# A change to a kernel

A Trainium2 kernel in raw Bass. Each change is traced through the code before it is run; then its result is given, and at the end why.

## The inputs

The reference program's inputs, by name, type and shape:

~~~text
L0_attn_hidden_states: float32 [1, 1024, 512]
L0_attn_qkv_w: float32 [12288, 512]
L0_attn_out_w: float32 [512, 4096]
L0_attn_gate_w: float32 [4096, 512]
L0_attn_norm_w: float32 [4096]
L0_ffn_w1: float32 [1376, 512]
L0_ffn_w3: float32 [1376, 512]
L0_ffn_w2: float32 [512, 1376]
L0_ffn_lora_A1: float32 [16, 512]
L0_ffn_lora_B1: float32 [1376, 16]
L0_ffn_lora_A3: float32 [16, 512]
L0_ffn_lora_B3: float32 [1376, 16]
L0_ffn_lora_A2: float32 [16, 1376]
L0_ffn_lora_B2: float32 [512, 16]
L1_attn_w_qkv: float32 [1536, 512]
L1_attn_q_ln_w: float32 [512]
L1_attn_q_ln_b: float32 [512]
L1_attn_k_ln_w: float32 [512]
L1_attn_k_ln_b: float32 [512]
L1_attn_w_out: float32 [512, 512]
L1_ffn_inter_w: float32 [512, 2048]
L1_ffn_inter_b: float32 [2048]
L1_ffn_output_w: float32 [2048, 512]
L1_ffn_output_b: float32 [512]
~~~

## The kernel

This version passes the check below. Parts that the changes do not touch are left out, as marked.

~~~python
import concourse.bass as bass
from concourse import mybir
from contextlib import ExitStack
F32 = mybir.dt.float32
F32R = mybir.dt.float32r
BF16 = mybir.dt.bfloat16
ALU = mybir.AluOpType
ACT = mybir.ActivationFunctionType
AX = mybir.AxisListType
P = 128
T = 1024
NT = T // P
D = 512
KT = D // P
BANK = 512
EPS = 1e-5
H0, DH0 = 32, 128
G4 = 4
NG = H0 // G4
NC = T // P
CST = 2 * P + 2
# ... lines 22 to 30 left out
def split_hi(engine, hi, src):
    return engine.tensor_scalar(hi, src, 1.0, 0.0, ALU.mult, ALU.add)
def take_wait(nc, top, step):
    if not isinstance(step, int):
        nc.gpsimd.tensor_tensor(top["tick"][:, :], top["neg_half"][:, 0:1], top["neg_half"][:, 1:2], ALU.mult)
class Sems:
# ... lines 37 to 40 left out
        if name not in self._known:
            self._known[name] = self._nc.alloc_semaphore(name=f"{self._stage}_{name}")
        return self._known[name]
    def _clear(self):
# ... lines 45 to 88 stand in the diff
    return nc.tensor.matmul(out, w_lo, x_hi, start=False, stop=stop)
def stage_attention0(nc, top, x_dram, wqkgv, wout, cst_dram, normw_dram):
    ctx = ExitStack()
    with ctx:
        def sb(name, shape, dt=F32):
            return ctx.enter_context(nc.sbuf_tensor(f"a0_{name}", shape, dt))
        s = Sems(nc, ctx, "a0")
        ps = ctx.enter_context(nc.psum_tensor("a0_ps", [P, 8, BANK], F32))
        flat = ps[:, :, :].rearrange("p b c -> p (b c)")
# ... lines 98 to 100 left out
        xh_h, xh_l = sb("xh_h", [P, KT, T], F32R), sb("xh_l", [P, KT, T], F32R)
        raw = sb("raw", [P, W4 + 512])
        w_h, w_l = sb("w_h", [P, G4, W4], F32R), sb("w_l", [P, G4, W4], F32R)
        o_h, o_l = sb("o_h", [P, 2, 512], F32R), sb("o_l", [P, 2, 512], F32R)
        cst = sb("cst", [P, 2, CST])
        nw = sb("nw", [P, H0])
        nw_half = sb("nw_half", [P, H0])
        v_nat = sb("v_nat", [P, NT, G4 * DH0])
# ... lines 109 to 114 left out
        g_h, g_l = sb("g_h", [P, 2, T], F32R), sb("g_l", [P, 2, T], F32R)
        sq, sq_sum = sb("sq", [P, T]), sb("sq_sum", [P, T])
        ms = sb("ms", [P, NT])
        rms = sb("rms", [P, NT])
# ... lines 119 to 124 stand in the diff
        block = ctx.enter_context(nc.Block())
        PROJ = [0, 7, 10, 13]
        Q_UNIT, K_UNIT, G_UNIT = [0, 1, 0, 1], [1, 0, 1, 0], [0, 1, 0, 1]
# ... lines 128 to 146 stand in the diff
                load_out(g, j)
                if more or j < 2:
                    sp.wait_ge(s("state_done"), g * G4 + j + 1)
                    sp.dma_start(cst[:, j % 2, :], cst_dram[g + (j + 2) // G4, (j + 2) % G4]
                                 ).then_inc(s(f"cst_in{j % 2}"), 16)
            for j in range(G4):
                step(0, j, True)
            with sp.Fori(1, NG - 1) as g:
                for j in range(G4):
                    step(g, j, True)
            for j in range(G4):
                step(NG - 1, j, False)
            sp.wait_ge(s("attn_done"), H0)
            sp.dma_start(x_again[:, :, :], x_dram.rearrange("(t p) d -> p t d", p=P)).then_inc(s("x_again_in"), 16)
        @block.gpsimd
# ... lines 162 to 174 stand in the diff
                m = g * G4 + j
                pool.wait_ge(s("rawo_in"), 16 * m + 16)
                take_wait(nc, top, g)
                split_hi(nc.gpsimd, o_h[:, j % 2, :], raw[:, W4:W4 + 512]).then_inc(s("o_hi"), 1)
# ... lines 179 to 186 stand in the diff
                    split_weights(g + 1, j)
                pool.wait_ge(s("out_done"), 8 * g + (4 if j >= 2 else 0))
                split_out(g, j)
            for j in range(G4):
                step(0, j, True)
            with pool.Fori(1, NG - 1) as g:
                for j in range(G4):
                    step(g, j, True)
            for j in range(G4):
                step(NG - 1, j, False)
            pool.wait_ge(s("ms_ready"), 1)
            nc.gpsimd.tensor_tensor(rms[:, :], ms[:, :], top["neg_half"][:, 0:NT], ALU.pow
                                    ).then_inc(s("rms_ready"), 1)
        @block.scalar
        def _(act):
            ln_scalar(nc, act, s, b)
# ... lines 203 to 206 left out
            def step(g, j, first):
                n = g * G4 + j
                done = 16 * g + PROJ[j]
                act.wait_ge(s("proj_done"), done + 1)
                if not first:
                    act.wait_ge(s("scores_done"), n)
                    act.wait_ge(s("q_decayed"), n)
                nc.scalar.activation(qT[:, :], UNIT[Q_UNIT[j]], ACT.Silu).then_inc(s("q_ready"), 1)
                act.wait_ge(s("proj_done"), done + 2)
                nc.scalar.activation(kT[:, :], UNIT[K_UNIT[j]], ACT.Silu).then_inc(s("k_ready"), 1)
                if not first:
                    square(n)
                if j == 0:
                    for i in range(4):
                        act.wait_ge(s("proj_done"), done + 3 + i)
                        nc.scalar.activation(v_nat[:, 2 * i:2 * i + 2, :].rearrange("p a b -> p (a b)"),
                                             UNIT[i % 2], ACT.Silu).then_inc(s("v_ready"), 1)
                act.wait_ge(s("proj_done"), done + (7 if j == 0 else 3))
                if not first:
                    act.wait_ge(s("gated"), n)
                nc.scalar.activation(th[:, :], UNIT[G_UNIT[j]], ACT.Tanh, scale=0.5).then_inc(s("gate_ready"), 1)
            for j in range(G4):
                step(0, j, j == 0)
            with act.Fori(1, NG) as g:
                for j in range(G4):
                    step(g, j, False)
            square(H0)
        @block.vector
# ... lines 235 to 243 stand in the diff
            def states(n, jp):
                dve.wait_ge(s("updates_done"), n)
                nc.vector.tensor_copy(state[:, 0, :], TU[:, 0:P]).then_inc(s("state_step"), 1)
                for c in range(1, NC - 1):
                    dve.wait_ge(s("state_step"), (NC - 2) * (n - 1) + c)
                    nc.vector.scalar_tensor_tensor(
                        out=state[:, c, :], in0=state[:, c - 1, :], scalar=cst[:, jp % 2, CST - 1:CST],
                        in1=TU[:, c * P:(c + 1) * P], op0=ALU.mult, op1=ALU.add
                    ).then_inc(s("state_step" if c < NC - 2 else "state_done"), 1)
            def gate(n, jp, pairs):
                nwcol = nw_half[:, n - 1:n] if isinstance(n, int) else nw_half[:, bass.ds(n - 1, 1)]
                dve.wait_ge(s("gate_ready"), n)
                dve.wait_ge(s("squared"), n)
                nc.vector.scalar_tensor_tensor(out=gt[:, :], in0=th[:, :], scalar=1.0, in1=SC,
                                               op0=ALU.add, op1=ALU.mult).then_inc(s("gated"), 1)
                dve.wait_ge(s("sq_added"), n - 1)
                nc.vector.tensor_tensor(sq_sum[:, :], sq_sum[:, :], sq[:, :], ALU.add).then_inc(s("sq_added"), 1)
# ... lines 261 to 263 left out
                nc.vector.tensor_scalar(g_h[:, jp % 2, :], gt[:, :], nwcol, None, ALU.mult).then_inc(s("g_hi"), 1)
                dve.wait_ge(s("g_hi"), n)
                nc.vector.scalar_tensor_tensor(out=g_l[:, jp % 2, :], in0=gt[:, :], scalar=nwcol,
                                               in1=g_h[:, jp % 2, :], op0=ALU.mult, op1=ALU.subtract
                                               ).then_inc(s("g_ready"), 1)
            def add_out(pair):
                dve.wait_ge(s("out_added"), 4 * pair)
                for i in range(4):
                    dve.wait_ge(s("out_done"), 4 * pair + i + 1)
                    a = acc[:, 2 * i:2 * i + 2, :].rearrange("p a b -> p (a b)")
                    nc.vector.tensor_tensor(a, a, UNIT[(i + 1) % 2], ALU.add).then_inc(s("out_added"), 1)
            def step(g, j, first):
                n = g * G4 + j
                jp = (j - 1) % G4
                if not first:
# ... lines 279 to 281 left out
                dve.wait_ge(s(f"cst_in{j % 2}"), 32 * g + 16 * (j // 2) + 16)
                nc.vector.tensor_tensor(heads_of(qdT[:, :]), heads_of(qT[:, :]),
                                        cst[:, j % 2:j % 2 + 1, P:2 * P].to_broadcast([P, NC, P]), ALU.mult
                                        ).then_inc(s("q_decayed"), 1)
                if j == 2 or (j == 0 and not first):
                    add_out(2 * g - (j == 0))
                dve.wait_ge(s("keys_turned"), n + 1)
                nc.vector.tensor_scalar(k_nat[:, :, :].rearrange("p c d -> p (c d)"), TU,
                                        cst[:, j % 2, 2 * P:2 * P + 1], None, ALU.mult
                                        ).then_inc(s("k_nat_ready"), 1)
                dve.wait_ge(s("scores_done"), n + 1)
                nc.vector.tensor_tensor(sd[:, :, :], heads_of(SC),
                                        cst[:, j % 2:j % 2 + 1, 0:P].to_broadcast([P, NC, P]), ALU.mult
                                        ).then_inc(s("sd_ready"), 1)
            for j in range(G4):
                step(0, j, j == 0)
            with dve.Fori(1, NG) as g:
                for j in range(G4):
                    step(g, j, False)
            states(H0, G4 - 1)
            gate(H0, G4 - 1, None)
            add_out(2 * NG - 1)
            dve.wait_ge(s("sq_summed"), 1)
            nc.vector.tensor_scalar(ms[:, :], SC[:, 0:NT], 1.0 / (H0 * DH0), EPS, ALU.mult, ALU.add
# ... lines 306 to 309 left out
            for t in range(NT):
                nc.vector.scalar_tensor_tensor(out=x[:, t, :], in0=acc[:, t, :], scalar=rms[:, t:t + 1],
                                               in1=x_again[:, t, :], op0=ALU.mult, op1=ALU.add).then_inc(s("x_out"), 1)
            dve.wait_ge(s("x_out"), NT)
# ... lines 314 to 323 stand in the diff
                        last = mm3(nc, UNIT[unit][:, q], w_h[:, j, w], w_l[:, j, w], xh_h[:, k, q], xh_l[:, k, q],
                                   k == 0, k == KT - 1)
                last.then_inc(s("proj_done"), 1)
            def project_v(i):
                for a in range(2):
                    t = slice((2 * i + a) * P, (2 * i + a + 1) * P)
                    out = UNIT[i % 2][:, a * BANK:(a + 1) * BANK]
                    for k in range(KT):
                        last = mm3(nc, out, xh_h[:, k, t], xh_l[:, k, t], w_h[:, k, 3 * 512:], w_l[:, k, 3 * 512:],
                                   k == 0, k == KT - 1)
                last.then_inc(s("proj_done"), 1)
            def output(i):
                for a in range(2):
                    t = slice((2 * i + a) * P, (2 * i + a + 1) * P)
                    out = UNIT[(i + 1) % 2][:, a * BANK:(a + 1) * BANK]
# ... lines 339 to 353 left out
            def update(n, jp):
                pe.wait_ge(s("k_nat_ready"), n)
                for c in range(NC - 1):
                    last = nc.tensor.matmul(TU[:, c * P:(c + 1) * P], k_nat[:, c, :],
                                            v_nat[:, c, jp * DH0:(jp + 1) * DH0], start=True, stop=True)
                last.then_inc(s("updates_done"), 1)
            def attend(n, jp):
# ... lines 361 to 363 left out
                for c in range(NC):
                    q = slice(c * P, (c + 1) * P)
                    last = nc.tensor.matmul(SC[:, q], v_nat[:, c, jp * DH0:(jp + 1) * DH0], sd[:, c, :],
# ... lines 367 to 370 left out
            def score(n, first):
                pe.wait_ge(s("k_ready"), n + 1)
                if not first:
                    pe.wait_ge(s("state_done"), n)
                for c in range(NC):
                    q = slice(c * P, (c + 1) * P)
                    last = nc.tensor.transpose(TU[:, q], kT[:, q], ident[:, :])
                last.then_inc(s("keys_turned"), 1)
                if not first:
                    pe.wait_ge(s("gated"), n)
                for c in range(NC):
                    q = slice(c * P, (c + 1) * P)
                    last = nc.tensor.matmul(SC[:, q], kT[:, q], qT[:, q], start=True, stop=True)
                last.then_inc(s("scores_done"), 1)
# ... lines 385 to 391 stand in the diff
                    elif j == 1 and group0:
# ... lines 393 to 399 stand in the diff
                        pe.wait_ge(s("gate_ready"), n)
                    else:
                        pe.wait_ge(s("out_added"), 8 * g + (0 if j == 1 else 4))
                project(K_UNIT[j], j, 512)
                if not first:
                    attend(n, jp)
                if j == 0:
                    pe.wait_ge(s("w_ready"), n + G4)
# ... lines 408 to 418 left out
                project(G_UNIT[j], j, 1024)
                if j == 0 and not first:
# ... lines 421 to 423 left out
                score(n, first)
            for j in range(G4):
                step(0, j, j == 0, True)
            with pe.Fori(1, NG) as g:
                for j in range(G4):
                    step(g, j, False, False)
            update(H0, G4 - 1)
            attend(H0, G4 - 1)
# ... lines 432 to 438 left out
def stage_ffn0(nc, top, w1_dram, w3_dram, w2_dram, lora_a_dram, lora_b2_dram):
    ctx = ExitStack()
    with ctx:
        def sb(name, shape, dt=F32):
            return ctx.enter_context(nc.sbuf_tensor(f"f0_{name}", shape, dt))
        s = Sems(nc, ctx, "f0")
        ps = ctx.enter_context(nc.psum_tensor("f0_ps", [P, 8, BANK], F32))
        H1, H3, DELTA, OUT = ps[:, 0, :], ps[:, 1, :], ps[:, 2, :], 4
        xh_h, xh_l = sb("xh_h", [P, KT, T], F32R), sb("xh_l", [P, KT, T], F32R)
        WC = 512 + P
        raw = {w: sb(f"raw{w}", [P, WC]) for w in (1, 3, 2)}
        w_h = {w: sb(f"w{w}_h", [P, WC], F32R) for w in (1, 3, 2)}
        w_l = {w: sb(f"w{w}_l", [P, 512], F32R) for w in (1, 3, 2)}
        w2m = sb("w2m", [P, D])
        la = sb("la", [P, 2, KT, LR])
        la_h, la_l = sb("la_h", [P, 2, KT, LR], F32R), sb("la_l", [P, 2, KT, LR], F32R)
# ... lines 455 to 458 left out
        silu = sb("silu", [P, BANK])
        g = sb("g", [P, BANK])
        g_h, g_l = sb("g_h", [P, BANK], F32R), sb("g_l", [P, BANK], F32R)
        x = top["x"]
        b = dict(top, ps=ps, xh_h=xh_h, xh_l=xh_l, xn=sb("xn", [P, 2, D]))
        block = ctx.enter_context(nc.Block())
        LO = slice(32, 64)
        LO_S = slice(64, 96)
# ... lines 467 to 470 left out
        def _(sp):
# ... lines 472 to 476 left out
            for half in range(2):
                for w in (1, 2, 3):
                    load(w, 0, half * NF0)
                with sp.Fori(1, NF0) as f:
                    for w in (1, 2, 3):
# ... lines 482 to 487 stand in the diff
            pool.wait_ge(s("la_hi"), 1)
            nc.gpsimd.tensor_tensor(la_l[:, :, :, :].rearrange("p a b c -> p (a b c)"),
                                    la[:, :, :, :].rearrange("p a b c -> p (a b c)"),
                                    la_h[:, :, :, :].rearrange("p a b c -> p (a b c)"), ALU.subtract
                                    ).then_inc(s("la_split"), 1)
# ... lines 493 to 495 left out
            nc.gpsimd.tensor_tensor(b2_st[LO, :], b2[LO, :], b2_st[LO, :], ALU.subtract).then_inc(s("b2_split"), 1)
            pool.wait_ge(s("b2_split"), 1)
            def split(w, step):
                pool.wait_ge(s(f"raw{w}_in"), 16 * step + 16)
                pool.wait_ge(s(f"h{w}_done"), step)
                take_wait(nc, top, step)
                split_hi(nc.gpsimd, w_h[w][:, :], raw[w][:, :]).then_inc(s(f"w{w}_hi"), 1)
                pool.wait_ge(s(f"w{w}_hi"), step + 1)
                nc.gpsimd.tensor_tensor(w_h[w][LO_S, 512:WC], raw[w][LO_S, 512:WC], w_h[w][LO_S, 512:WC],
                                        ALU.subtract).then_inc(s(f"w{w}_lora"), 1)
                pool.wait_ge(s(f"w{w}_lora"), step + 1)
                nc.gpsimd.tensor_tensor(w_l[w][:, :], raw[w][:, 0:512], w_h[w][:, 0:512], ALU.subtract
                                        ).then_inc(s(f"w{w}_split"), 1)
            def split_a2(step):
# ... lines 510 to 512 left out
                split_hi(nc.gpsimd, w_h[2][:, 512:WC], raw[2][:, 512:WC]).then_inc(s("a2_hi"), 1)
                pool.wait_ge(s("a2_hi"), step + 1)
                nc.gpsimd.tensor_tensor(w_h[2][LO_S, 512:WC], raw[2][LO_S, 512:WC], w_h[2][LO_S, 512:WC],
                                        ALU.subtract).then_inc(s("a2_split"), 1)
                pool.wait_ge(s("a2_split"), step + 1)
            def split_w2(step):
                pool.wait_ge(s("w2_merged"), step + 1)
                pool.wait_ge(s("out_step"), step)
                take_wait(nc, top, step)
                split_hi(nc.gpsimd, w_h[2][:, 0:512], w2m[:, :]).then_inc(s("w2_hi"), 1)
# ... lines 523 to 531 stand in the diff
                split_w2(step)
                split(3, step + 1)
            turn(0)
            with pool.Fori(1, 2 * NF0 - 1) as step:
# ... lines 536 to 539 left out
        def _(act):
            ln_scalar(nc, act, s, b)
            for i in range(2):
                act.wait_ge(s("low_done"), i + 1)
                nc.scalar.activation(low[:, i, :], flat(ps[0:LR, 2 * i:2 * i + 2, :]), ACT.Copy, scale=LORA_SCALE
# ... lines 545 to 553 left out
        def _(dve):
            ln_vector(nc, dve, s, b)
            for i in range(2):
# ... lines 557 to 559 left out
                nc.vector.tensor_tensor(low_st[LO, i, :], low[LO, i, :], low_st[LO, i, :], ALU.subtract
                                        ).then_inc(s("low_split"), 1)
            def merge(step):
# ... lines 563 to 565 left out
                nc.vector.scalar_tensor_tensor(out=w2m[:, :], in0=DELTA, scalar=LORA_SCALE, in1=raw[2][:, 0:512],
                                               op0=ALU.mult, op1=ALU.add).then_inc(s("w2_merged"), 1)
            def product(step):
# ... lines 569 to 571 left out
                nc.vector.tensor_tensor(g[:, :], silu[:, :], H3, ALU.mult).then_inc(s("g_made"), 1)
# ... lines 573 to 575 left out
                nc.vector.tensor_tensor(g_l[:, :], g[:, :], g_h[:, :], ALU.subtract).then_inc(s("g_split"), 1)
            for half in range(2):
# ... lines 578 to 583 left out
                for i in range(4):
                    t = 4 * half + i
                    nc.vector.tensor_tensor(x[:, t, :], x[:, t, :], ps[:, OUT + i, :], ALU.add
                                            ).then_inc(s("out_added"), 1)
# ... lines 588 to 603 stand in the diff
                q = slice(half * BANK, (half + 1) * BANK)
                for k in range(KT):
                    c = slice(k * P, (k + 1) * P)
                    mm3(nc, bank, w_h[w][:, c], w_l[w][:, c], xh_h[:, k, q], xh_l[:, k, q], k == 0, False)
                nc.tensor.matmul(bank, w_h[w][0:LR, 512:WC], low_st[:, (w - 1) // 2, q], start=False, stop=True
                                 ).then_inc(s(f"h{w}_done"), 1)
            def out(start, stop, step):
                pe.wait_ge(s("g_split"), step)
                pe.wait_ge(s("w2_split"), step)
                for i in range(4):
                    t = slice(i * P, (i + 1) * P)
                    last = mm3(nc, ps[:, OUT + i, :], g_h[:, t], g_l[:, t], w_h[2][:, 0:512], w_l[2][:, :],
                               start, stop)
                last.then_inc(s("out_step"), 1)
            def step(n, half, out_start, out_stop):
# ... lines 619 to 621 left out
                if out_start is not None:
# ... lines 623 to 625 left out
                nc.tensor.matmul(DELTA, w_h[2][0:LR, 512:WC], b2_st[:, :], start=True, stop=True
# ... lines 627 to 639 left out
def stage_attention1(nc, top, a):
    ctx = ExitStack()
    with ctx:
        def sb(name, shape, dt=F32):
            return ctx.enter_context(nc.sbuf_tensor(f"a1_{name}", shape, dt))
# ... lines 645 to 651 left out
def attention1_qkv(nc, top, q2, k2, v1, w_dram, ln_dram):
    ctx = ExitStack()
    with ctx:
        def sb(name, shape, dt=F32):
            return ctx.enter_context(nc.sbuf_tensor(f"a1q_{name}", shape, dt))
        s = Sems(nc, ctx, "a1q")
        ps = ctx.enter_context(nc.psum_tensor("a1q_ps", [P, 8, BANK], F32))
        xh_h, xh_l = sb("xh_h", [P, KT, T], F32R), sb("xh_l", [P, KT, T], F32R)
        raw = sb("raw", [P, KT * D])
        w_h, w_l = sb("w_h", [P, 2, KT * D], F32R), sb("w_l", [P, 2, KT * D], F32R)
# ... lines 662 to 666 left out
        b = dict(top, ps=ps, xh_h=xh_h, xh_l=xh_l, xn=sb("xn", [P, 2, D]))
# ... lines 668 to 674 left out
        def _(sp):
            for c in range(3):
                if c:
                    sp.wait_ge(s("w_split"), c)
                sp.dma_start(raw[:, :], w_dram[c]).then_inc(s("raw_in"), 16)
# ... lines 680 to 683 left out
        def _(pool):
            def split(c):
                pool.wait_ge(s("raw_in"), 16 * c + 16)
                split_hi(nc.gpsimd, w_h[:, c % 2, :], raw[:, :]).then_inc(s("w_hi"), 1)
                pool.wait_ge(s("w_hi"), c + 1)
                nc.gpsimd.tensor_tensor(w_l[:, c % 2, :], raw[:, :], w_h[:, c % 2, :], ALU.subtract
                                        ).then_inc(s("w_split"), 1)
            def scale_shift(m):
                pool.wait_ge(s("normed"), m + 1)
                c, r = m // NT, m % R
                nc.gpsimd.tensor_tensor(cl[:, r, :], cl[:, r, :], wb[:, 2 * c, :], ALU.mult).then_inc(s("scaled"), 1)
# ... lines 695 to 702 stand in the diff
                if m < QK:
                    r = m % R
                    pool.wait_ge(s("stats"), m + 1)
                    nc.gpsimd.tensor_scalar(ve[:, r:r + 1], mv[:, r, 1:2], 1.0, EPS, ALU.mult, ALU.add
                                            ).then_inc(s("ve"), 1)
                    pool.wait_ge(s("ve"), m + 1)
                    nc.gpsimd.tensor_tensor(rs[:, r:r + 1], ve[:, r:r + 1], top["neg_half"][:, 0:1], ALU.pow
# ... lines 710 to 712 left out
                if m == NT + 1:
                    pool.wait_ge(s("proj_done"), NT)
                    split(2)
        @block.scalar
        def _(act):
            ln_scalar(nc, act, s, b)
            for m in range(QK):
                act.wait_ge(s("shifted"), m + 1)
                nc.scalar.copy(half(m, 0).bitcast(F32R), by_head(cl[:, m % R, :])).then_inc(s("hi"), 1)
        @block.vector
        def _(dve):
            nc.vector.memset(v1[:, :, :, DH1:DH1 + 1], 1.0).then_inc(s("ones"), 1)
            ln_vector(nc, dve, s, b)
            def normalise(m):
                r = m % R
                dve.wait_ge(s("rs"), m + 1)
                nc.vector.tensor_scalar(cl[:, r, :], cl[:, r, :], mv[:, r, 0:1], rs[:, r:r + 1],
                                        ALU.subtract, ALU.mult).then_inc(s("normed"), 1)
            def low_half(m):
                dve.wait_ge(s("hi"), m + 1)
                nc.vector.tensor_tensor(half(m, 1).bitcast(F32R), by_head(cl[:, m % R, :]), half(m, 0),
                                        ALU.subtract).then_inc(s("lo"), 1)
            for m in range(3 * NT):
                r = m % R
                dve.wait_ge(s("proj_done"), m + 1)
                if m < QK:
                    if m >= R:
                        dve.wait_ge(s("lo"), m - R + 1)
                    nc.vector.tensor_scalar(cl[:, r, :], ps[:, m % 8, :], CLIP, -CLIP, ALU.min, ALU.max
# ... lines 742 to 745 left out
                    nc.vector.bn_aggr(mv[:, r, :], st[:, r, :]).then_inc(s("stats"), 1)
                else:
                    nc.vector.tensor_scalar(v1[:, m % NT, :, 0:DH1], by_head(ps[:, m % 8, :]), CLIP, -CLIP,
# ... lines 749 to 752 left out
                    low_half(m - 3)
            dve.wait_ge(s("lo"), QK)
            dve.wait_ge(s("clipped"), 3 * NT)
# ... lines 756 to 764 stand in the diff
                    pe.wait_ge(s("clipped"), m - 7)
                for k in range(KT):
                    w = slice(k * D, (k + 1) * D)
                    last = mm3(nc, ps[:, m % 8, :], xh_h[:, k, t], xh_l[:, k, t], w_h[:, c % 2, w], w_l[:, c % 2, w],
                               k == 0, k == KT - 1)
# ... lines 770 to 774 left out
def attention1_heads(nc, top, q2, k2, v1, attn, a):
    ctx = ExitStack()
    with ctx:
        def sb(name, shape, dt=F32):
            return ctx.enter_context(nc.sbuf_tensor(f"a1h_{name}", shape, dt))
        s = Sems(nc, ctx, "a1h")
        ps = ctx.enter_context(nc.psum_tensor("a1h_ps", [P, 8, BANK], F32))
        two = lambda i: ps[:, i:i + 2, :].rearrange("p a b -> p (a b)")
        S = [two(0), two(2)]
        M = [ps[:, 4, :], ps[:, 5, :]]
        R = [ps[:, 0, :], ps[:, 2, :]]
# ... lines 786 to 790 left out
        KTs = [sb(f"KT{i}", [ROWS, T], F32R) for i in range(4)]
# ... lines 792 to 803 left out
        AUG = slice(QROW, ROWS)
        GROUPS = H1 // 4
        PIECES = [(t, 0, (t + 1) * P) for t in range(4)]
        for t in range(4, NT):
            PIECES += [(t, 0, BANK), (t, 1, (t - 3) * P)]
# ... lines 809 to 858 left out
        def _(act):
            act.wait_ge(s("const_in"), 48)
            nc.scalar.copy(mask[:, :, :], maskf[:, :, :]).then_inc(s("act_const"), 1)
            nc.scalar.copy(identb[:, :], ident[:, :]).then_inc(s("act_const"), 1)
            def stacks(pairs, e):
                act.wait_ge(s("turned"), 2 * pairs + 1)
                nc.scalar.copy(QT[e][0:QROW, :], S[0][0:QROW, :]).then_inc(s("stacks_first"), 1)
                act.wait_ge(s("turned"), 2 * pairs + 2)
                nc.scalar.copy(KTs[e][0:QROW, :], S[1][0:QROW, :]).then_inc(s("stacks_first"), 1)
# ... lines 868 to 873 left out
            def take_output(i):
# ... lines 875 to 877 left out
                nc.scalar.copy(osb[:, :], O).then_inc(s("o_taken"), 1)
# ... lines 879 to 895 left out
        def _(dve):
# ... lines 897 to 914 left out
            def sum_rows(i, half):
# ... lines 916 to 918 left out
                nc.vector.tensor_reduce(orow[:, 4 * half:4 * half + 4, :],
                                        R[half].rearrange("p (t c d) -> p t d c", t=4, c=4)[:, :, 0:V1, :],
                                        AX.X, ALU.add).then_inc(s("rows_summed"), 1)
            def scale_rows(i):
# ... lines 923 to 926 left out
                nc.vector.tensor_tensor(attn[:, :, cols], orow[:, :, 0:DH1], rsum[:, :, :].to_broadcast([P, NT, DH1]),
                                        ALU.mult).then_inc(s("rows_scaled"), 1)
# ... lines 929 to 971 left out
        def _(pe):
# ... lines 973 to 1044 left out
            def step(i, e, g, first=False, ahead=2, turning=True):
# ... lines 1046 to 1048 left out
                if e % 2 == 0 and turning:
# ... lines 1050 to 1052 left out
                    drained = [[(s(f"stacks_{n}"), 2 * pair + 3 + kt) for n in ("first", "second")] for kt in range(2)]
# ... lines 1054 to 1092 left out
def attention1_out(nc, top, attn, w_dram):
    ctx = ExitStack()
    with ctx:
        def sb(name, shape, dt=F32):
            return ctx.enter_context(nc.sbuf_tensor(f"a1o_{name}", shape, dt))
        s = Sems(nc, ctx, "a1o")
        ps = ctx.enter_context(nc.psum_tensor("a1o_ps", [P, 8, BANK], F32))
        t_h, t_l = sb("t_h", [P, KT, T], F32R), sb("t_l", [P, KT, T], F32R)
        raw = sb("raw", [P, KT * D])
        w_h, w_l = sb("w_h", [P, KT * D], F32R), sb("w_l", [P, KT * D], F32R)
# ... lines 1103 to 1106 left out
        def _(sp):
            sp.dma_start(raw[:, :], w_dram).then_inc(s("raw_in"), 16)
        @block.gpsimd
        def _(pool):
            pool.wait_ge(s("raw_in"), 16)
            split_hi(nc.gpsimd, w_h[:, :], raw[:, :]).then_inc(s("w_hi"), 1)
            pool.wait_ge(s("w_hi"), 1)
            nc.gpsimd.tensor_tensor(w_l[:, :], raw[:, :], w_h[:, :], ALU.subtract).then_inc(s("w_split"), 1)
        @block.scalar
        def _(act):
            for t in range(NT):
                act.wait_ge(s("turned"), t + 1)
                nc.scalar.copy(t_h[:, :, t * P:(t + 1) * P], bank(t)).then_inc(s("hi"), 1)
        @block.vector
        def _(dve):
            for t in range(NT):
                dve.wait_ge(s("hi"), t + 1)
                nc.vector.tensor_tensor(t_l[:, :, t * P:(t + 1) * P], bank(t), t_h[:, :, t * P:(t + 1) * P],
                                        ALU.subtract).then_inc(s("lo"), 1)
            for t in range(NT):
                dve.wait_ge(s("out_done"), t + 1)
                nc.vector.tensor_tensor(x[:, t, :], x[:, t, :], ps[:, t, :], ALU.add).then_inc(s("added"), 1)
            dve.wait_ge(s("added"), NT)
        @block.tensor
        def _(pe):
            for t in range(NT):
                for k in range(KT):
                    last = nc.tensor.transpose(ps[:, t, k * P:(k + 1) * P], attn[:, t, k * P:(k + 1) * P],
# ... lines 1135 to 1137 left out
            for t in range(NT):
                pe.wait_ge(s("lo"), t + 1)
                q = slice(t * P, (t + 1) * P)
                for k in range(KT):
                    w = slice(k * D, (k + 1) * D)
                    last = mm3(nc, ps[:, t, :], t_h[:, k, q], t_l[:, k, q], w_h[:, w], w_l[:, w],
                               k == 0, k == KT - 1)
                last.then_inc(s("out_done"), 1)
def stage_ffn1(nc, top, w1_dram, w2_dram, b1_dram, b2_dram, out_dram):
    ctx = ExitStack()
    with ctx:
        def sb(name, shape, dt=F32):
            return ctx.enter_context(nc.sbuf_tensor(f"f1_{name}", shape, dt))
        s = Sems(nc, ctx, "f1")
        ps = ctx.enter_context(nc.psum_tensor("f1_ps", [P, 8, BANK], F32))
        OUT = 4
        xh_h, xh_l = sb("xh_h", [P, KT, T], F32R), sb("xh_l", [P, KT, T], F32R)
        raw = {w: sb(f"raw{w}", [P, 2, 512]) for w in (1, 2)}
        w_h = {w: sb(f"w{w}_h", [P, 2, 512], F32R) for w in (1, 2)}
        w_l = {w: sb(f"w{w}_l", [P, 2, 512], F32R) for w in (1, 2)}
        b1 = sb("b1", [P, NF1])
        b2 = sb("b2", [P, D])
        h = sb("h", [P, 2, BANK])
        h_h, h_l = sb("h_h", [P, 2, BANK], F32R), sb("h_l", [P, 2, BANK], F32R)
        x = top["x"]
        b = dict(top, ps=ps, xh_h=xh_h, xh_l=xh_l, xn=sb("xn", [P, 2, D]))
# ... lines 1164 to 1186 left out
        def _(pool):
            def split(w, turn, i, used=None):
                pool.wait_ge(s(f"raw{w}_in{i}"), 16 * turn + 16)
                if used is not None:
                    pool.wait_ge(s(used), 2 * turn + i - 1)
                take_wait(nc, top, turn)
                split_hi(nc.gpsimd, w_h[w][:, i, :], raw[w][:, i, :]).then_inc(s(f"w{w}_hi"), 1)
# ... lines 1194 to 1204 stand in the diff
                nc.gpsimd.tensor_tensor(x[:, t, :], x[:, t, :], b2[:, :], ALU.add).then_inc(s("b2_added"), 1)
            with pool.Fori(1, NF1) as turn:
                for i in range(2):
                    split(1, turn, i, "h_done")
                    split(2, turn, i, "out_step")
        @block.scalar
        def _(act):
            ln_scalar(nc, act, s, b)
            act.wait_ge(s("b_in"), 32)
            def gelu(n, i, bias):
                act.wait_ge(s("h_done"), n + 1)
                if not (isinstance(n, int) and n < 2):
                    act.wait_ge(s("h_split"), n - 1)
                nc.scalar.activation(h[:, i, :], ps[:, i, :], ACT.Gelu_apprx_tanh, bias=bias
# ... lines 1219 to 1226 left out
        def _(dve):
            ln_vector(nc, dve, s, b)
            def split(n, i):
                dve.wait_ge(s("h_ready"), n + 1)
                if not (isinstance(n, int) and n < 2):
                    dve.wait_ge(s("out_step"), n - 1)
                nc.vector.tensor_copy(h_h[:, i, :], h[:, i, :]).then_inc(s("h_hi"), 1)
                dve.wait_ge(s("h_hi"), n + 1)
                nc.vector.tensor_tensor(h_l[:, i, :], h[:, i, :], h_h[:, i, :], ALU.subtract).then_inc(s("h_split"), 1)
            for half in range(2):
                for i in range(2):
                    split(i + half * NF1, i)
                with dve.Fori(1, PAIRS) as f2:
                    for i in range(2):
                        split(2 * f2 + i + half * NF1, i)
                dve.wait_ge(s("out_step"), (half + 1) * NF1)
                dve.wait_ge(s("b2_added"), NT)
                for i in range(4):
                    t = 4 * half + i
                    nc.vector.tensor_tensor(x[:, t, :], x[:, t, :], ps[:, OUT + i, :], ALU.add
# ... lines 1247 to 1254 stand in the diff
                    pe.wait_ge(s("h_ready"), n - 1)
                q = slice(half * BANK, (half + 1) * BANK)
                for k in range(KT):
                    c = slice(k * P, (k + 1) * P)
                    last = mm3(nc, ps[:, i, :], w_h[1][:, i, c], w_l[1][:, i, c], xh_h[:, k, q], xh_l[:, k, q],
                               k == 0, k == KT - 1)
                last.then_inc(s("h_done"), 1)
            def out(n, i, start, stop):
                pe.wait_ge(s("h_split"), n)
                pe.wait_ge(s("w2_split"), n)
                for j in range(4):
                    t = slice(j * P, (j + 1) * P)
                    last = mm3(nc, ps[:, OUT + j, :], h_h[:, i, t], h_l[:, i, t], w_h[2][:, i, :], w_l[2][:, i, :],
                               start, stop)
                last.then_inc(s("out_step"), 1)
            for half in range(2):
                n0 = half * NF1
                hidden(n0, half, 0)
                if half:
                    out(n0, 1, False, True)
# ... lines 1275 to 1280 stand in the diff
                        hidden(2 * f2 + i + n0, half, i)
                        out(2 * f2 + i + n0, 1 - i, False, False)
            out(2 * NF1, 1, False, True)
def program(nc, a, out):
    ctx = ExitStack()
    with ctx:
        def sb(name, shape, dt=F32):
            return ctx.enter_context(nc.sbuf_tensor(name, shape, dt))
        top = {
# ... lines 1290 to 1296 stand in the diff
        stage_attention1(nc, top, a)
        stage_ffn1(nc, top, a["f1_w1"], a["f1_w2"], a["f1_b1"], a["f1_b2"], out)
def decays():
# ... lines 1300 to 1310 left out
    return c.astype(np.float32).reshape(NG, G4, P, CST)
# ... lines 1312 to 1327 left out
def arrange(inputs):
    import numpy as np
    f = {k: np.asarray(v) for k, v in inputs.items()}
    qkv = f["L0_attn_qkv_w"].reshape(NG, G4, 3, DH0, KT, P)
    gate = f["L0_attn_gate_w"].reshape(NG, G4, DH0, KT, P)
    across = lambda w: w.transpose(0, 1, 4, 3, 2).reshape(NG, G4, P, 512)
    v = qkv[:, :, 2].transpose(0, 3, 4, 1, 2).reshape(NG, KT, P, 512)
# ... lines 1335 to 1340 left out
    def hidden_tiles(w, lora_b):
        t = pad(w).reshape(NF0, P, KT, P).transpose(0, 3, 2, 1).reshape(NF0, P, 512)
# ... lines 1343 to 1346 left out
    lora_a = [stacked(f[n], LR).reshape(LR, KT, P).transpose(2, 1, 0) for n in ("L0_ffn_lora_A1", "L0_ffn_lora_A3")]
    return {
# ... lines 1349 to 1353 left out
        "a1_wqkv": f["L1_attn_w_qkv"].T.reshape(KT, P, 3, D).transpose(2, 1, 0, 3).reshape(3, P, KT * D),
        "a1_ln": np.stack([f[f"L1_attn_{n}"] for n in ("q_ln_w", "q_ln_b", "k_ln_w", "k_ln_b")]),
        "a1_wout": f["L1_attn_w_out"].T.reshape(KT, P, D).transpose(1, 0, 2).reshape(P, KT * D),
# ... lines 1357 to 1381 left out
~~~

## The check

Each version is built for the chip and then run in the instruction-level simulator with its race detector on. The run must end, and the outputs must be finite and agree with the reference within bounds. A version can fail by a data race, a semaphore race, a deadlock, NaN or inf, wrong values, a read of memory that it has not written, or a refusal by the build. The simulator fills memory that was never written with NaN and refuses most reads of bytes that still belong to an earlier tile.

## Change 1, to the kernel above

~~~diff
--- before.py
+++ after.py
@@ -45,44 +45,53 @@
         self._nc.clear_and_free_semaphores(list(self._known.values()))
         self._nc.all_engine_barrier()
 def ln_vector(nc, dve, s, b, x_ready=None):
-    for t in range(NT):
+    ahead = 3
+    def stats(t):
         if x_ready is not None:
             dve.wait_ge(*x_ready(t))
         nc.vector.bn_stats(b["stats"][:, t, :], b["x"][:, t, :]).then_inc(s("ln_stats"), 1)
         dve.wait_ge(s("ln_stats"), t + 1)
         nc.vector.bn_aggr(b["meanvar"][:, t, :], b["stats"][:, t, :]).then_inc(s("ln_meanvar"), 1)
-    dve.wait_ge(s("ln_rstd"), 2)
+    for t in range(ahead):
+        stats(t)
+    for t in range(NT):
+        if t + ahead < NT:
+            stats(t + ahead)
+        dve.wait_ge(s("ln_hi"), t + 1)
+        nc.vector.tensor_tensor(b["xh_l"][:, :, t * P:(t + 1) * P],
+                                b["ps"][:, t, :].rearrange("p (k q) -> p k q", k=KT),
+                                b["xh_h"][:, :, t * P:(t + 1) * P], ALU.subtract).then_inc(s("ln_lo"), 1)
+def ln_gpsimd(nc, pool, s, b, t):
+    one = slice(t, t + 1)
+    pool.wait_ge(s("ln_meanvar"), t + 1)
+    nc.gpsimd.tensor_scalar(b["var_eps"][:, one], b["meanvar"][:, t, 1:2], 1.0, EPS, ALU.mult, ALU.add
+                            ).then_inc(s("ln_var_eps"), 1)
+    pool.wait_ge(s("ln_var_eps"), t + 1)
+    nc.gpsimd.tensor_tensor(b["rstd"][:, one], b["var_eps"][:, one], b["neg_half"][:, one], ALU.pow
+                            ).then_inc(s("ln_rstd"), 1)
+    pool.wait_ge(s("ln_rstd"), t + 1)
+    nc.gpsimd.tensor_scalar(b["shift"][:, one], b["meanvar"][:, t, 0:1], b["rstd"][:, one], -1.0, ALU.mult, ALU.mult
+                            ).then_inc(s("ln_shift"), 1)
+def ln_scalar(nc, act, s, b):
     for t in range(NT + 1):
         if t < NT:
+            act.wait_ge(s("ln_shift"), t + 1)
             if t >= 2:
-                dve.wait_ge(s("ln_transposed"), t - 1)
-            nc.vector.tensor_scalar(b["xn"][:, t % 2, :], b["x"][:, t, :], b["meanvar"][:, t, 0:1],
-                                    b["rstd"][:, t:t + 1], ALU.subtract, ALU.mult).then_inc(s("ln_normed"), 1)
+                act.wait_ge(s("ln_transposed"), t - 1)
+            nc.scalar.activation(b["xn"][:, t % 2, :], b["x"][:, t, :], ACT.Identity, bias=b["shift"][:, t:t + 1],
+                                 scale=b["rstd"][:, t:t + 1]).then_inc(s("ln_normed"), 1)
         if t >= 1:
             u = t - 1
-            dve.wait_ge(s("ln_hi"), u + 1)
-            nc.vector.tensor_tensor(b["xh_l"][:, :, u * P:(u + 1) * P],
-                                    b["ps"][:, u, :].rearrange("p (k q) -> p k q", k=KT),
-                                    b["xh_h"][:, :, u * P:(u + 1) * P], ALU.subtract).then_inc(s("ln_lo"), 1)
-def ln_gpsimd(nc, pool, s, b):
-    pool.wait_ge(s("ln_meanvar"), NT)
-    nc.gpsimd.tensor_scalar(b["var_eps"][:, :], b["meanvar"][:, :, 1], 1.0, EPS, ALU.mult, ALU.add
-                            ).then_inc(s("ln_rstd"), 1)
-    pool.wait_ge(s("ln_rstd"), 1)
-    nc.gpsimd.tensor_tensor(b["rstd"][:, :], b["var_eps"][:, :], b["neg_half"][:, 0:NT], ALU.pow
-                            ).then_inc(s("ln_rstd"), 1)
-def ln_tensor(nc, pe, s, b):
-    for t in range(NT):
+            act.wait_ge(s("ln_transposed"), u + 1)
+            nc.scalar.copy(b["xh_h"][:, :, u * P:(u + 1) * P],
+                           b["ps"][:, u, :].rearrange("p (k q) -> p k q", k=KT)).then_inc(s("ln_hi"), 1)
+def ln_tensor(nc, pe, s, b, tiles):
+    for t in tiles:
         pe.wait_ge(s("ln_normed"), t + 1)
         for k in range(KT):
             last = nc.tensor.transpose(b["ps"][:, t, k * P:(k + 1) * P], b["xn"][:, t % 2, k * P:(k + 1) * P],
                                        b["ident"][:, :])
         last.then_inc(s("ln_transposed"), 1)
-def ln_scalar(nc, act, s, b):
-    for t in range(NT):
-        act.wait_ge(s("ln_transposed"), t + 1)
-        nc.scalar.copy(b["xh_h"][:, :, t * P:(t + 1) * P],
-                       b["ps"][:, t, :].rearrange("p (k q) -> p k q", k=KT)).then_inc(s("ln_hi"), 1)
 def mm3(nc, out, w_hi, w_lo, x_hi, x_lo, start, stop):
     nc.tensor.matmul(out, w_hi, x_hi, start=start, stop=False)
     nc.tensor.matmul(out, w_hi, x_lo, start=False, stop=False)
@@ -119,6 +128,7 @@
         ones = sb("ones", [P, 1])
         x = acc = top["x"]
         x_again = v_nat
+        early = [v_nat[:, 4 * i:4 * i + 4, :].rearrange("p a b -> p (a b)") for i in range(2)]
         b = dict(top, ps=ps, xh_h=xh_h, xh_l=xh_l, xn=gt[:, :].rearrange("p (a b) -> p a b", a=2))
         ident = top["ident"]
         heads_of = lambda ap: ap.rearrange("p (c q) -> p c q", c=NC)
@@ -128,19 +138,21 @@
         @block.sync
         def _(sp):
             for t in range(NT):
-                sp.dma_start(x[:, t, :], x_dram[t * P:(t + 1) * P, :]).then_inc(s("x_in"), 16)
+                sp.dma_start(x[:, t, :], x_dram[t * P:(t + 1) * P, :]).then_inc(s(f"x_in{t}"), 16)
             sp.dma_start(ident[:, :], top["ident_dram"]).then_inc(s("ident_in"), 16)
             sp.dma_start(nw[:, :], normw_dram).then_inc(s("nw_in"), 16)
-            def load_weights(g, j):
-                sp.wait_ge(s("w_ready"), g * G4 + j)
+            def load_weights(g, j, split=None):
+                sp.wait_ge(s("w_ready"), g * G4 + j if split is None else split)
                 sp.dma_start(raw[:, 0:W4], wqkgv[g, j]).then_inc(s("raw_in"), 16)
             def load_out(g, j):
                 sp.wait_ge(s("o_ready"), g * G4 + j)
                 sp.dma_start(raw[:, W4:W4 + 512], wout[g, j]).then_inc(s("rawo_in"), 16)
-            for j in range(G4):
-                load_weights(0, j)
-                if j < 2:
-                    sp.dma_start(cst[:, j, :], cst_dram[0, j]).then_inc(s(f"cst_in{j}"), 16)
+            load_weights(0, 0)
+            for j in (1, 2):
+                sp.dma_start(early[j - 1], wqkgv[0, j]).then_inc(s(f"early_in{j}"), 16)
+            load_weights(0, 3, 1)
+            for j in range(2):
+                sp.dma_start(cst[:, j, :], cst_dram[0, j]).then_inc(s(f"cst_in{j}"), 16)
             def step(g, j, more):
                 if more:
                     load_weights(g + 1, j)
@@ -162,13 +174,13 @@
         def _(pool):
             nc.gpsimd.memset(top["neg_half"][:, :], -0.5).then_inc(s("pool_const"), 1)
             pool.wait_ge(s("pool_const"), 1)
-            ln_gpsimd(nc, pool, s, b)
             def split_weights(g, j):
                 m = g * G4 + j
-                pool.wait_ge(s("raw_in"), 16 * m + 16)
+                nth = 1 if isinstance(m, int) and m == 0 else m - 1
+                pool.wait_ge(s("raw_in"), 16 * nth)
                 take_wait(nc, top, g)
                 split_hi(nc.gpsimd, w_h[:, j, :], raw[:, 0:W4]).then_inc(s("w_hi"), 1)
-                pool.wait_ge(s("w_hi"), m + 1)
+                pool.wait_ge(s("w_hi"), nth)
                 nc.gpsimd.tensor_tensor(w_l[:, j, :], raw[:, 0:W4], w_h[:, j, :], ALU.subtract
                                         ).then_inc(s("w_ready"), 1)
             def split_out(g, j):
@@ -179,8 +191,11 @@
                 pool.wait_ge(s("o_hi"), m + 1)
                 nc.gpsimd.tensor_tensor(o_l[:, j % 2, :], raw[:, W4:W4 + 512], o_h[:, j % 2, :], ALU.subtract
                                         ).then_inc(s("o_ready"), 1)
-            for j in range(G4):
-                split_weights(0, j)
+            for t in range(NT):
+                ln_gpsimd(nc, pool, s, b, t)
+                if t == 3:
+                    split_weights(0, 0)
+            split_weights(0, 3)
             def step(g, j, more):
                 pool.wait_ge(s("proj_done"), 16 * g + [7, 10, 13, 16][j])
                 if more:
@@ -235,9 +250,16 @@
         def _(dve):
             nc.vector.memset(ones[:, :], 1.0).then_inc(s("dve_const"), 1)
             nc.vector.memset(sq_sum[:, :], 0.0).then_inc(s("dve_const"), 1)
+            ln_vector(nc, dve, s, b, lambda t: (s(f"x_in{t}"), 16))
+            dve.wait_ge(s("w_ready"), 1)
+            for j in (1, 2):
+                dve.wait_ge(s(f"early_in{j}"), 16)
+                nc.vector.tensor_copy(w_h[:, j, :], early[j - 1]).then_inc(s("early_hi"), 1)
+                dve.wait_ge(s("early_hi"), j)
+                nc.vector.tensor_tensor(w_l[:, j, :], early[j - 1], w_h[:, j, :], ALU.subtract
+                                        ).then_inc(s("w_ready"), 1)
             dve.wait_ge(s("nw_in"), 16)
             nc.vector.tensor_scalar(nw_half[:, :], nw[:, :], 0.5, None, ALU.mult).then_inc(s("dve_const"), 1)
-            ln_vector(nc, dve, s, b, lambda t: (s("x_in"), 16 * (t + 1)))
             dve.wait_ge(s("ln_normed"), NT)
             nc.vector.memset(acc[:, :, :], 0.0).then_inc(s("dve_const"), 1)
             dve.wait_ge(s("dve_const"), 4)
@@ -314,10 +336,12 @@
         @block.tensor
         def _(pe):
             pe.wait_ge(s("ident_in"), 16)
-            ln_tensor(nc, pe, s, b)
-            pe.wait_ge(s("ln_lo"), NT)
-            def project(unit, j, c0):
+            def project(unit, j, c0, first=False):
                 for half in range(2):
+                    if first:
+                        ln_tensor(nc, pe, s, b, range(4 * half, 4 * half + 4))
+                        pe.wait_ge(s("ln_lo"), 4 * half + 4)
+                        pe.wait_ge(s("w_ready"), 1)
                     q = slice(half * BANK, (half + 1) * BANK)
                     for k in range(KT):
                         w = slice(c0 + k * P, c0 + (k + 1) * P)
@@ -385,7 +409,8 @@
             def step(g, j, first, group0):
                 n = g * G4 + j
                 jp = (j - 1) % G4
-                pe.wait_ge(s("w_ready"), n + 1)
+                if not first:
+                    pe.wait_ge(s("w_ready"), n + 1)
                 if not first:
                     if j in (0, 2):
                         pe.wait_ge(s("k_ready"), n)
@@ -393,7 +418,7 @@
                         pe.wait_ge(s("v_ready"), 4)
                     else:
                         pe.wait_ge(s("out_added"), 8 * g + (-1 if j == 1 else 3))
-                project(Q_UNIT[j], j, 0)
+                project(Q_UNIT[j], j, 0, first)
                 if not first:
                     update(n, jp)
                     if j in (0, 2) or (j == 1 and group0):
@@ -482,6 +507,8 @@
                         load(w, f, f + half * NF0)
         @block.gpsimd
         def _(pool):
+            for t in range(4):
+                ln_gpsimd(nc, pool, s, b, t)
             pool.wait_ge(s("la_in"), 16)
             split_hi(nc.gpsimd, la_h[:, :, :, :].rearrange("p a b c -> p (a b c)"),
                      la[:, :, :, :].rearrange("p a b c -> p (a b c)")).then_inc(s("la_hi"), 1)
@@ -523,9 +550,10 @@
                 pool.wait_ge(s("w2_hi"), step + 1)
                 nc.gpsimd.tensor_tensor(w_l[2][:, :], w2m[:, :], w_h[2][:, 0:512], ALU.subtract
                                         ).then_inc(s("w2_split"), 1)
+            for t in range(4, NT):
+                ln_gpsimd(nc, pool, s, b, t)
             split(1, 0)
             split(3, 0)
-            ln_gpsimd(nc, pool, s, b)
             def turn(step):
                 split_a2(step)
                 split(1, step + 1)
@@ -588,16 +616,17 @@
             dve.wait_ge(s("out_added"), NT)
         @block.tensor
         def _(pe):
-            ln_tensor(nc, pe, s, b)
-            pe.wait_ge(s("la_split"), 1)
-            pe.wait_ge(s("ln_lo"), NT)
-            for i in range(2):
-                for half in range(2):
-                    q = slice(half * BANK, (half + 1) * BANK)
+            for half in range(2):
+                ln_tensor(nc, pe, s, b, range(4 * half, 4 * half + 4))
+                pe.wait_ge(s("la_split"), 1)
+                pe.wait_ge(s("ln_lo"), 4 * half + 4)
+                q = slice(half * BANK, (half + 1) * BANK)
+                for i in range(2):
                     for k in range(KT):
                         last = mm3(nc, ps[0:LR, 2 * i + half, :], la_h[:, i, k, :], la_l[:, i, k, :],
                                    xh_h[:, k, q], xh_l[:, k, q], k == 0, k == KT - 1)
-                last.then_inc(s("low_done"), 1)
+                    if half:
+                        last.then_inc(s("low_done"), 1)
             pe.wait_ge(s("low_split"), 2)
             pe.wait_ge(s("b2_split"), 1)
             def hidden(w, bank, half):
@@ -695,8 +724,10 @@
                 pool.wait_ge(s("scaled"), m + 1)
                 nc.gpsimd.tensor_tensor(cl[:, r, :], cl[:, r, :], wb[:, 2 * c + 1, :], ALU.add
                                         ).then_inc(s("shifted"), 1)
-            split(0)
-            ln_gpsimd(nc, pool, s, b)
+            for t in range(NT):
+                ln_gpsimd(nc, pool, s, b, t)
+                if t == 1:
+                    split(0)
             split(1)
             pool.wait_ge(s("wb_in"), 64)
             for m in range(QK + 1):
@@ -756,9 +787,11 @@
             dve.wait_ge(s("ones"), 1)
         @block.tensor
         def _(pe):
-            ln_tensor(nc, pe, s, b)
-            pe.wait_ge(s("ln_lo"), NT)
+            ln_tensor(nc, pe, s, b, range(2))
             for m in range(3 * NT):
+                if m < NT:
+                    ln_tensor(nc, pe, s, b, range(m + 2, min(m + 3, NT)))
+                    pe.wait_ge(s("ln_lo"), m + 1)
                 c, t = m // NT, slice((m % NT) * P, (m % NT + 1) * P)
                 pe.wait_ge(s("w_split"), c + 1)
                 if m >= 8:
@@ -1194,11 +1227,14 @@
                 pool.wait_ge(s(f"w{w}_hi"), 2 * turn + i + 1)
                 nc.gpsimd.tensor_tensor(w_l[w][:, i, :], raw[w][:, i, :], w_h[w][:, i, :], ALU.subtract
                                         ).then_inc(s(f"w{w}_split"), 1)
+            for t in range(4):
+                ln_gpsimd(nc, pool, s, b, t)
             split(1, 0, 0)
+            for t in range(4, NT):
+                ln_gpsimd(nc, pool, s, b, t)
             split(1, 0, 1)
             split(2, 0, 0)
             split(2, 0, 1)
-            ln_gpsimd(nc, pool, s, b)
             pool.wait_ge(s("b_in"), 32)
             pool.wait_ge(s("ln_normed"), NT)
             for t in range(NT):
@@ -1247,8 +1283,8 @@
                                             ).then_inc(s("out_added"), 1)
         @block.tensor
         def _(pe):
-            ln_tensor(nc, pe, s, b)
-            pe.wait_ge(s("ln_lo"), NT)
+            ln_tensor(nc, pe, s, b, range(4))
+            pe.wait_ge(s("ln_lo"), 4)
             def hidden(n, half, i):
                 pe.wait_ge(s("w1_split"), n + 1)
                 if not (isinstance(n, int) and n < 2):
@@ -1275,6 +1311,9 @@
                 hidden(n0 + 1, half, 1)
                 if half:
                     pe.wait_ge(s("out_added"), 4)
+                else:
+                    ln_tensor(nc, pe, s, b, range(4, NT))
+                    pe.wait_ge(s("ln_lo"), NT)
                 out(n0 + 1, 0, True, False)
                 with pe.Fori(1, PAIRS) as f2:
                     for i in range(2):
@@ -1290,7 +1329,7 @@
             "x": sb("x", [P, NT, D]), "ident": sb("ident", [P, P]),
             "ident_dram": a["ident_in"], "neg_half": sb("neg_half", [P, 32]), "tick": sb("tick", [P, 1]),
             "stats": sb("stats", [P, NT, 6]), "meanvar": sb("meanvar", [P, NT, 2]),
-            "var_eps": sb("var_eps", [P, NT]), "rstd": sb("rstd", [P, NT]),
+            "var_eps": sb("var_eps", [P, NT]), "rstd": sb("rstd", [P, NT]), "shift": sb("shift", [P, NT]),
         }
         stage_attention0(nc, top, a["x_in"], a["a0_wqkgv"], a["a0_wout"], a["a0_cst"], a["a0_normw"])
         stage_ffn0(nc, top, a["f0_w1"], a["f0_w3"], a["f0_w2"], a["f0_lora_a"], a["f0_lora_b2"])
~~~

### Trace

1. The hunks in the diff's order.
   - LN helpers: normalisation moves from VectorE to ScalarE. `ln_gpsimd` works per tile, with new `shift` and semaphores `ln_var_eps`, `ln_shift`. `ln_vector` keeps statistics three tiles ahead.
   - attention0 buffers: `early` is two views of `v_nat`.
   - attention0 sync: `x_in{t}` per tile; weights 1 and 2 go to `early` with `early_in1/2`; weight 3 waits `w_ready` 1.
   - attention0 gpsimd: counts `nth` on `raw_in` and `w_hi`; splits 0 and 3 only.
   - attention0 vector: splits 1 and 2, incrementing `early_hi` and `w_ready`.
   - attention0 tensor: LN transposes move inside the first `project`; the first `w_ready` wait moves too.
   - ffn0, qkv, ffn1: LN is interleaved with weight splits and matmuls.
   - `program`: `shift`, [P, 8].

2. LN arithmetic and operands. Shift is `meanvar[:, t, 0:1]` times `rstd` times -1.0, and ScalarE forms `x*rstd + shift`, which equals (x - mean)*rstd. The Trainium skill's ScalarE page allows bias and scale as per-partition pointer operands. All Pool operands are SBUF, [P, 1]. `b = dict(top, ...)` carries `shift` in all four users.
   Who writes before the read? Pool waits `ln_rstd` t+1 before the shift, and ScalarE waits `ln_shift` t+1, so both operands are complete. `neg_half` is memset in attention0 and waited through `pool_const`.
   The x bytes reach ScalarE through `x_in{t}`, `ln_meanvar` and `ln_shift` in turn.

3. Does the LN pipeline run without a cycle? VectorE issues stats 0, 1, 2, then at t=0 stats 3 and a wait on `ln_hi` 1. ScalarE copies tile u only after waiting `ln_shift` u+2, because iteration t=u+1 normalises first. That needs stats u+1, which VectorE issued before its wait for `ln_hi` u+1. Middle: `ln_hi` 4 needs `ln_shift` 5 and stats 4, issued at t=1. Last: t=8 skips normalisation and copies tile 7. `xn[t % 2]` is rewritten after `ln_transposed` t-1, meaning tile t-2 is read. The chain closes provided Pool reaches each tile without waiting on a later matmul; the next steps check that per stage.

4. attention0, halves. PE transposes tiles 0-3, waits `ln_lo` 4 and `w_ready` 1, then projects tokens 0-511. Pool gives `w_ready` 1 after tile 3, from `raw_in` 16, with no PE dependency; it then does tiles 4-7. `ln_lo` 4 needs `ln_shift` 5, hence `split_weights(0, 0)` finished: no cycle. The second half transposes tiles 4-7 into banks 4-7 after the first half has been projected.
   Could that overwrite the projection? It would if `UNIT[0]` lay in banks 4-7. The definition of UNIT is in omitted lines. Were it banks 0-3, half 0 writes a bank freed by `ln_lo` 4 and tiles 4-7 do not touch it. Nothing printed shows a clash.

5. `w_ready` now has two incrementing engines. Can a wait be met by the wrong increment?
   - Value 1: VectorE executes `dve.wait_ge(s("w_ready"), 1)` before its splits, and Pool's split 3 needs `raw_in` 32, whose DMA is issued after `load_weights(0, 3, 1)` sees 1. Only Pool's split 0 can supply it.
   - Values 2 to 4 come from VectorE j=1, j=2 and Pool j=3 in no fixed order. PE's wait for 2 is in step(0, 1). Before it, step(0, 0) contains `if j == 0: pe.wait_ge(s("w_ready"), n + G4)`, which is 4 and needs all of them.
   - SP's next wait is `load_weights(1, 0)` at 4, again all of them. Its DMA overwrites `raw` only after split 3.
   - Value 5 is Pool's `split_weights(1, 0)`, after `proj_done` 7, which follows PE's wait for 4.
   No wait distinguishes the unordered increments.

6. Counts. Loads into `raw` are (0,0), (0,3), (1,0): `raw_in` 16, 32, 48. `nth` is 1 for m=0, 2 for m=3, 3 for m=4; within the Fori it is m-1. `w_hi` has the same count, since VectorE uses `early_hi`, waited at 1 and 2. Later `w_ready` totals remain m+1, as VectorE supplied two.

7. `early` against `v_nat`. Each view is 4*512 = 2048 columns; the slice `3 * 512:` of 512 columns for v and the early view agree with W4 = 2048 (`across` and `v` each give 512). VectorE reads after `early_in{j}`. ScalarE writes `v_nat` after `proj_done` 3, which follows PE's wait for `w_ready` 4, so both early splits are done. Pool's later write of `w_h[:, 1]` waits `proj_done` 10. `tensor_copy` into F32R is the form ffn1 uses for `h_h`. The subtract waits `early_hi` j.

8. x and gt reuse. The `acc` memset waits `ln_normed` 8, so ScalarE has read x; VectorE's own statistics finished through `ln_stats` waits. `dve_const` still reaches 4: ones, sq_sum, nw_half, acc. `gt` is rewritten only after `gate_ready`, far behind the transposes.

9. ffn0. Pool does tiles 0-3, then the LoRA splits, then tiles 4-7; the printed lines between wait only for DMAs and Pool's own results, with lines 493-495 omitted. PE half 0 waits `la_split` and `ln_lo` 4; neither needs PE matmuls. Matmul banks are 0 and 2 in half 0, then 1 and 3 in half 1, while tiles 4-7 use banks 4-7. `low_done` reaches 1 after bank 1 and 2 after bank 3. ScalarE's i=0 reads banks 0-1 while PE writes bank 3: separate banks, and the PSUM page has MATMULs complete in program order, so bank 0 is done. The LN has also released those banks.

10. qkv. PE transposes 0 and 1; m=0 adds tile 2 and waits `ln_lo` 1; m=5 adds tile 7; m=6 and m=7 get empty ranges. Tile m+2 goes to bank m+2 before projection m+2 writes there, and projection m follows `ln_lo` m+1. Pool runs `split(0)` after tile 1 from `raw_in` only. VectorE's clipping loop starts after LN, and PE needs `clipped` only from m=8, so nothing turns back.

11. ffn1. Pool: tiles 0-3, `split(1, 0, 0)`, tiles 4-7, the other splits. PE: transposes 0-3, `ln_lo` 4, hidden 0 in bank 0, hidden 1 in bank 1 with `w1_split` 2.
    Does hidden 1 wait for itself? `w1_split` 2 needs Pool's tile 7, hence stats 7, issued at VectorE t=4 before the wait for `ln_hi` 5. PE's tiles 4-7 are not needed. Then banks 4-7 are transposed, `ln_lo` 8 is awaited, and `out` writes them. Pool's b2 addition waits `ln_normed` 8, and `ln_meanvar` 8 covers VectorE's reads.

12. Space grows by 32 bytes per partition for `shift`. The total cannot be formed, but the growth is small.

13. Forecast: no fault is found on the printed lines. The riskiest access is the VectorE and Pool sharing of `w_ready`, closed by `pe.wait_ge(s("w_ready"), n + G4)` and the wait for 1 ahead of both later writers. What remains is the unseen UNIT layout and a detector stricter than the waits require; a semaphore race would be the likeliest failure.

Verdict before the run: it passes the check (chance of passing: 77 in 100).

### Result

The version passed the check.

## Why change 1 passed

A near version failed with a semaphore race:

~~~text
SemaphoreRace: DVE (I-653) waits for semaphore $100 a0_x_in >= 16, which can be met by SP (I-52) (incremented it to 16) and also by SP (I-58) (incremented it to 112): on hardware the wait may pass after either.
~~~

From that version to this one:

~~~diff
--- before.py
+++ after.py
@@ -139,5 +139,5 @@
         def _(sp):
             for t in range(NT):
-                sp.dma_start(x[:, t, :], x_dram[t * P:(t + 1) * P, :]).then_inc(s("x_in"), 16)
+                sp.dma_start(x[:, t, :], x_dram[t * P:(t + 1) * P, :]).then_inc(s(f"x_in{t}"), 16)
             sp.dma_start(ident[:, :], top["ident_dram"]).then_inc(s("ident_in"), 16)
             sp.dma_start(nw[:, :], normw_dram).then_inc(s("nw_in"), 16)
@@ -251,5 +251,5 @@
             nc.vector.memset(ones[:, :], 1.0).then_inc(s("dve_const"), 1)
             nc.vector.memset(sq_sum[:, :], 0.0).then_inc(s("dve_const"), 1)
-            ln_vector(nc, dve, s, b, lambda t: (s("x_in"), 16 * (t + 1)))
+            ln_vector(nc, dve, s, b, lambda t: (s(f"x_in{t}"), 16))
             dve.wait_ge(s("w_ready"), 1)
             for j in (1, 2):
~~~

The place most easily broken is the first read of x. The change moves `ln_vector` ahead of the `nw_in` wait in VectorE's stream, right after two memsets, so statistics on tile t run while later x loads are in flight. Each load now has its own semaphore, `.then_inc(s(f"x_in{t}"), 16)`, and VectorE waits `(s(f"x_in{t}"), 16)`, so 16 can come from that load alone.

The near version kept one `x_in` for all eight loads. Its message says a wait for 16 "can be met by SP (I-52)" and by I-58, which brought it to 112 = 7 × 16. The first load and, by that count, the seventh share a counter nothing orders. The Trainium skill's DMA page states the rule: two DMAs in flight on one semaphore can fill the count before the earlier data has landed; use one semaphore per in-flight slot.

The earlier passing kernel also shared `x_in`. There `dve.wait_ge(s("nw_in"), 16)` stood before `ln_vector`, and the `nw` load is issued after every x load. Likely that wait put all the increments ahead of VectorE's first statistics wait in the simulator; no run isolates it.

The shared `w_ready` holds too: VectorE waits for 1 before adding, SP for 1 before the weight 3 load, and PE for `n + G4` = 4.

On a chip. No chip run of this version is shown, and a pass in the simulator leaves that open.

The trace in hindsight. The forecast was right. Steps 3 to 7 carry the pass: `ln_hi` 4 needs stats 4, issued at t=1; `raw_in` runs 16, 32, 48; `w_ready` reaches 4 before PE's step(0, 1).

The `x_in{t}` split, whose absence failed the near version, got only passing mentions in steps 1 and 2 and was not tested against the moved `ln_vector`. Step 13 placed the greatest risk on `w_ready`.

Step 4 rested on the left-out layout of UNIT, step 7's W4 on an inference, and step 9 partly on left-out lines. The pass settles these doubts, and that of a stricter detector, for the simulator only.

To carry over. When a change moves a consumer ahead of a wait that came after a whole batch of DMAs, check whether those DMAs share one semaphore; if they do, intermediate counts may no longer identify which load has landed, and where a wait takes such an intermediate count, a load whose increment it does not count and which is ordered neither after the wait nor after the increments that the wait counts calls for a cure, such as its own semaphore, as here.
